# A change to a kernel

A Trainium2 kernel in Tile. Each change is traced through the code before it is run; then its result is given, and at the end why.

## The inputs

From the reference program:

~~~python
kernel_name = 'mk_gnn_resnorm_d1_gnn_r8_db2771'
_drawn_inputs = setup_inputs
def setup_inputs(seed: int=0):
    np.random.seed(seed)
    _w = jnp.asarray
    def _rec_inputs():
        import jax
        import jax.numpy as jnp
        _gk = jax.random.key(seed)
        x = -0.000202 + 1 * jax.random.normal(jax.random.fold_in(_gk, 1), (6250, 128), jnp.float32)
        _s = jax.random.randint(jax.random.fold_in(_gk, 2), (100000,), 0, 6250, jnp.int32)
        _d = jax.random.randint(jax.random.fold_in(_gk, 3), (100000,), 0, 6250, jnp.int32)
        _loop = jnp.arange(6250, dtype=jnp.int32)
        src = jnp.concatenate([_s, _d, _loop])
        dst = jnp.concatenate([_d, _s, _loop])
        _o = jnp.argsort(dst, stable=True)
        src = src[_o]
        dst = dst[_o]
        edge_attr_128 = -6.47781e-05 + 0.999943 * jax.random.normal(jax.random.fold_in(_gk, 11), (206250, 128), jnp.float32)
        return (x, src, dst, edge_attr_128)
    x, src, dst, edge_attr_128 = _rec_inputs()
    def _L0_gnn_setup():
        import jax, jax.numpy as jnp
        import numpy as np
        N_NODES = 6250
        N_EDGES = 200000
        DIM_H = 128
        N_HEADS = 8
        OUT_DIM = DIM_H // N_HEADS
        key = jax.random.key(seed)
        ks = jax.random.split(key, 7)
        scale = 1.0 / np.sqrt(DIM_H)
        return {'h': jax.random.normal(ks[0], (N_NODES, DIM_H), dtype=jnp.float32), 'edge_attr': jax.random.normal(ks[1], (N_EDGES, DIM_H), dtype=jnp.float32), 'WQ': jax.random.normal(ks[2], (DIM_H, DIM_H), dtype=jnp.float32) * scale, 'WK': jax.random.normal(ks[3], (DIM_H, DIM_H), dtype=jnp.float32) * scale, 'WV': jax.random.normal(ks[4], (DIM_H, DIM_H), dtype=jnp.float32) * scale, 'WE': jax.random.normal(ks[5], (DIM_H, DIM_H), dtype=jnp.float32) * scale, 'edge_index': jax.random.randint(ks[6], (2, N_EDGES), 0, N_NODES, dtype=jnp.int64)}
    _L0_gnn_all = _L0_gnn_setup()
    _L0_gnn_in = {k: v for k, v in _L0_gnn_all.items() if k in ('WQ', 'WK', 'WV', 'WE')}
    del _L0_gnn_all
    return {'x': x, 'src': src, 'dst': dst, 'edge_attr_128': edge_attr_128, 'L0_gnn_WQ': _L0_gnn_in['WQ'], 'L0_gnn_WK': _L0_gnn_in['WK'], 'L0_gnn_WV': _L0_gnn_in['WV'], 'L0_gnn_WE': _L0_gnn_in['WE']}
def setup_inputs(seed=0):
    import zlib
    import numpy as np
    out = dict(_drawn_inputs(seed))
    spreads = {}
    factors = {}
    for name, (base, spread) in spreads.items():
        noise = np.random.default_rng([zlib.crc32(name.encode()), seed]).standard_normal(out[name].shape)
        drawn = base * np.exp(spread * noise) if base else spread * noise
        out[name] = jnp.asarray(drawn.astype(out[name].dtype))
    for name, factor in factors.items():
        out[name] = (out[name] * factor).astype(out[name].dtype)
    return out
~~~

## The kernel

This version passes the check below.

~~~python
from contextlib import ExitStack
import concourse.bass as bass
import concourse.tile as tile
from concourse import mybir
from concourse.bass import ds
from concourse._compat import with_exitstack
F32 = mybir.dt.float32
I32 = mybir.dt.int32
BF16 = mybir.dt.bfloat16
U8 = mybir.dt.uint8
AF = mybir.ActivationFunctionType
ALU = mybir.AluOpType
AX = mybir.AxisListType
P = 128
N, E, D, H, DH = 6250, 206250, 128, 8, 16
NT = (E + P - 1) // P
EPAD = NT * P
B = 4
G = 4
HW = 64
HALF = 16
DRIFT = 24
LEFT, RIGHT = 1, 1
XC = LEFT + N + RIGHT
MW = D + H
CH = 8
GB = 13
XB = 12
LOCK = XB + 6
STEP = 3
GLEAD = 2
OHB = 3
TAIL = 8
NX = 7
LAST = NT - TAIL
QL = N // P
HEAD = 132
NG = (NT + G - 1) // G
AHEAD = 2
EB = 6
SLAG = 2
WT = 8
RC = 16
NJ = (NT + WT - 1) // WT
QW = 42
QP = 3
QROWS = QP * QW
QLOOK = 3
QREG = 16
COL0 = 26
COLP = (11,5)
COLN = 16
COLV = 70
COLL = 8
ROWB = 44
ROWR = 6
ROWN = 16
ROWL = 3
ROWW = 320
RING = 4096
MR = 3 * WT + 2
QR = 5
SUMS = 8
XT_AT = RING + P
NB = (N + P - 1) // P
def cut_batches():
    out, t = [], 0
    while t < NT:
        k = B
        if t >= NT - TAIL:
            k = 2 if NT - t > 3 else 1
        out.append(range(t, t + k))
        t += k
    return out
def column_tiles():
    batches = cut_batches()
    at = (COL0 + k * COLP[0] // COLP[1] for k in range(len(batches)))
    return [batches[b][-1] for b in at if b < len(batches) and batches[b][-1] < NT - TAIL - 4 * B]
def col_runs(v):
    n = len(column_tiles()) * (P - COLV, COLV)[v]
    return -(-n // (COLN * P))
def column_runs(srcT, v):
    import numpy as np
    cols = srcT.reshape(NT, P)[column_tiles()]
    cols = (cols[:, :P - COLV], cols[:, P - COLV:])[v].ravel()
    runs = np.zeros((col_runs(v) * P, COLN), cols.dtype)
    runs.ravel()[:len(cols)] = cols
    return np.ascontiguousarray(runs.reshape(col_runs(v), P, COLN).transpose(1, 0, 2).reshape(P, -1))
def row_tiles():
    batches = cut_batches()
    at = (ROWB + k * P // ROWR for k in range(len(batches)))
    return [batches[b][B - 2] for b in at if b < len(batches) and batches[b][-1] < NT - TAIL - 4 * B]
def row_runs():
    return -(-len(row_tiles()) * P // (ROWN * P))
def row_numbers(srcT):
    import numpy as np
    rows = srcT.reshape(NT, P)[row_tiles()].ravel()
    runs = np.zeros((row_runs() * P, ROWN), rows.dtype)
    runs.ravel()[:len(rows)] = rows
    return np.ascontiguousarray(runs.reshape(row_runs(), P, ROWN).transpose(1, 0, 2).reshape(P, -1))
def pair_of(t):
    return (t // (2 * G), t // G % 2) if t < LAST else (NT, 1)
def pair_start(k):
    return (2 * k * G * N + NT // 2) // NT - DRIFT
def window_start(t):
    k, half = pair_of(t)
    return QL * P + HW if k == NT else pair_start(k) + HALF * half
def q_built(j):
    return min(NB, (j * N // NJ + 3 * P - 1) // P)
@with_exitstack
def edge_attention(ctx: ExitStack, tc: tile.TileContext, x, xT, srcT, srcA, srcV, srcR, dstT, dstB, dst0, bnd, loB, onB, onQ, eaT,
                   wq, wkv, we, out, kv, qtab, qs, relD, relO):
    nc = tc.nc
    cp = ctx.enter_context(tc.tile_pool(name="const", bufs=1))
    xz = cp.tile([P, XC, 2], F32, name="xz")
    xT_sb = xz[:, :, 0]
    C0 = min(NT, HEAD)
    src_sb = [cp.tile([P, C0], I32, name="src0"), cp.tile([P, max(1, NT - C0)], I32, name="src1")]
    nc.sync.dma_start(src_sb[0], srcT[:, :C0])
    wkv_sb = cp.tile([D, 2 * D], F32, name="wkv_sb")
    nc.scalar.dma_start(wkv_sb, wkv)
    wq_sb = cp.tile([D, D], F32, name="wq_sb")
    we_sb = cp.tile([D, D], F32, name="we_sb")
    nc.scalar.dma_start(we_sb, we)
    nc.scalar.dma_start(wq_sb, wq)
    steps5 = cp.tile([MR, WT * HW], BF16, name="steps5")
    steps_q = cp.tile([QR, QROWS], BF16, name="steps_q")
    nc.sync.dma_start(steps_q, onQ)
    nc.sync.dma_start(steps5, onB)
    ones = cp.tile([P, 1], F32, name="ones")
    nc.vector.memset(ones, 1.0)
    minus = cp.tile([P, P], BF16, name="minus")
    iota_f = cp.tile([P, P], F32, name="iota_f")
    shift = cp.tile([P, 3 * P], F32, name="shift")
    ident = cp.tile([P, P], F32, name="ident")
    onehots = [cp.tile([P, 2, B, P], F32, name=f"onehot{i}") for i in range(OHB)]
    cnt_i = cp.tile([1, 1], I32, name="cnt_i")
    batches = cut_batches()
    nbat = len(batches)
    col_batches = [t // B for t in column_tiles()]
    row_batches = [t // B for t in row_tiles()]
    row_at = cp.tile([P, row_runs(), ROWN], I32, name="row_at")
    kv_flat = kv.rearrange("n f -> (n f)")
    col_at = [cp.tile([P, col_runs(v), COLN], I32, name=f"col_at{v}") for v in range(2)]
    def src_col(t):
        return src_sb[0][:, t:t + 1] if t < C0 else src_sb[1][:, t - C0:t - C0 + 1]
    with ExitStack() as fast:
        ip = fast.enter_context(tc.tile_pool(name="init", bufs=1))
        ep = fast.enter_context(tc.tile_pool(name="edges", bufs=EB))
        cuts = [XC * i // NX for i in range(NX + 1)]
        for i, (a, b) in enumerate(zip(cuts, cuts[1:])):
            st = ep.tile([P, CH * P], F32, name="ea")
            nc.sync.dma_start(st[:, :b - a], xT[:, a:b])
            if i % 2:
                nc.vector.tensor_copy(xT_sb[:, a:b], st[:, :b - a])
            else:
                nc.scalar.copy(xT_sb[:, a:b], st[:, :b - a])
        lo_sb = ip.tile([P, 2, 2], I32, name="lo_sb")
        nc.scalar.dma_start(lo_sb, loB.rearrange("(g p) h -> p g h", p=P))
        io_i = ip.tile([P, 3 * P], I32, name="io_i")
        nc.gpsimd.iota(io_i, pattern=[[1, 3 * P]], base=-P, channel_multiplier=-1)
        io2 = ip.tile([P, P], I32, name="io2")
        nc.gpsimd.iota(io2, pattern=[[1, P]], base=0, channel_multiplier=0)
        nc.vector.tensor_scalar(shift[:HW], io_i[:HW], 0, None, op0=ALU.is_equal)
        nc.vector.tensor_scalar(shift[HW:], io_i[HW:], HALF - HW, None, op0=ALU.is_equal)
        nc.vector.tensor_scalar(ident, io_i[:, P:2 * P], 0, None, op0=ALU.is_equal)
        nc.vector.tensor_scalar(minus, ident, -1.0, None, op0=ALU.mult)
        for h in range(2):
            for tl in onehots:
                nc.vector.memset(tl[:, h, :, HW - HW * h:P - HW * h], 0.0)
        nc.vector.tensor_copy(iota_f, io2)
        dB_sb = [ip.tile([P, WT * P], I32, name="dB_sb", bufs=1)]
        nc.scalar.dma_start(dB_sb[0][:min(P, NJ)], dstB[:min(P, NJ)])
        bnd_c = ip.tile([P, (NJ + P - 1) // P], I32, name="bnd_c")
        nc.scalar.dma_start(bnd_c, bnd[1:].rearrange("o (g p) -> p (o g)", p=P))
        starts = ip.tile([1, NJ], I32, name="starts")
        nc.scalar.dma_start(starts, dst0)
        bnd_r = ip.tile([1, NJ], I32, name="bnd_r")
        nc.scalar.dma_start(bnd_r, bnd[:1, :NJ])
        nc.vector.tensor_tensor(starts, starts, bnd_r, op=ALU.min)
        nc.vector.tensor_scalar(starts, starts, QP, None, op0=ALU.mult)
        third = ip.tile([P, 1], I32, name="third")
        nc.gpsimd.iota(third, pattern=[[0, 1]], base=0, channel_multiplier=21846)
        nc.vector.tensor_scalar(third, third, 16, None, op0=ALU.arith_shift_right)
        node = ip.tile([P, 1], F32, name="node")
        nc.vector.tensor_copy(node, third)
        cn = ip.tile([P, 16], F32, name="cn")
        nc.vector.memset(cn, 0.0)
        counts = []
        def count(rows, cl, vals, hi):
            nc.vector.tensor_scalar(cl, vals, 0.0, float(hi), op0=ALU.max, op1=ALU.min)
            nc.vector.tensor_tensor(cl, cl, vals, op=ALU.is_equal)
            nc.vector.tensor_reduce(cn[:rows, len(counts):len(counts) + 1], cl, axis=AX.X, op=ALU.add)
            counts.append(rows)
        def from_window(i):
            a, k = i * P, min(P, NJ - i * P)
            if i == len(dB_sb):
                dB_sb.append(ip.tile([P, WT * P], I32, name="dB_sb", bufs=1))
                nc.sync.dma_start(dB_sb[i][:k], dstB[a:a + k])
            yield
            d = dB_sb[i]
            w = ip.tile([P, 1], F32, name="wq0", bufs=2)
            nc.vector.tensor_tensor(w[:k], d[:k, :1], bnd_c[:k, i:i + 1], op=ALU.min)
            r = ip.tile([P, WT * P], BF16, name="relq", bufs=1)
            nc.vector.tensor_scalar(r[:k], d[:k], w[:k], None, op0=ALU.subtract)
            nc.sync.dma_start(relD[a:a + k, 0], r[:k])
            cl = ep.tile([P, CH * P], F32, name="ea")
            nc.vector.tensor_tensor(cl[:k], r[:k], r[:k], op=ALU.mult)
            r2 = ip.tile([P, WT * P], BF16, name="relq2", bufs=1)
            nc.scalar.copy(r2[:k], cl[:k])
            nc.sync.dma_start(relD[a:a + k, 1], r2[:k])
            yield
            v = ip.tile([P, WT * P], BF16, name="relv", bufs=1)
            nc.vector.tensor_tensor(v[:k], cl[:k], r2[:k], op=ALU.subtract)
            nc.sync.dma_start(relD[a:a + k, 2], v[:k])
            yield
            cl = ep.tile([P, CH * P], F32, name="ea")
            u = ip.tile([P, 2, WT * P], BF16, name="relo", bufs=1)
            nc.vector.tensor_tensor(u[:k, 0].rearrange("p (h e) -> p h e", h=2),
                                    d[:k].rearrange("p (h e) -> p h e", h=2),
                                    lo_sb[:k, i, :, None].to_broadcast([k, 2, WT * P // 2]), op=ALU.subtract)
            nc.sync.dma_start(relO[a:a + k, 0], u[:k, 0])
            nc.vector.tensor_tensor(cl[:k], u[:k, 0], u[:k, 0], op=ALU.mult)
            nc.scalar.copy(u[:k, 1], cl[:k])
            nc.sync.dma_start(relO[a:a + k, 1], u[:k, 1])
            yield
            v = ip.tile([P, WT * P], BF16, name="relv", bufs=1)
            nc.vector.tensor_tensor(v[:k], cl[:k], u[:k, 1], op=ALU.subtract)
            nc.sync.dma_start(relO[a:a + k, 2], v[:k])
            for rel, hi in ((r, QW - 1), (u[:, 0], HW - 1)):
                yield
                cl = ep.tile([P, CH * P], F32, name="ea")
                count(k, cl[:k], rel[:k], hi)
        def late_loads():
            if NT > C0:
                nc.sync.dma_start(src_sb[1], srcT[:, C0:])
        def count_inside():
            nc.vector.tensor_reduce(cn[:, :1], cn, axis=AX.X, op=ALU.add)
            pc = psT.tile([1, 1], F32, name="pc", tag="oT")
            nc.tensor.matmul(pc, cn[:, :1], ones, start=True, stop=True)
            nc.vector.tensor_copy(cnt_i, pc)
        gp = fast.enter_context(tc.tile_pool(name="gather", bufs=GB))
        wp = fast.enter_context(tc.tile_pool(name="work", bufs=3))
        rp = fast.enter_context(tc.tile_pool(name="rows", bufs=2))
        sp = fast.enter_context(tc.tile_pool(name="sums", bufs=7))
        psE = fast.enter_context(tc.tile_pool(name="psE", bufs=1, space=bass.MemoryType.PSUM))
        psQ = fast.enter_context(tc.tile_pool(name="psQ", bufs=1, space=bass.MemoryType.PSUM))
        psT = fast.enter_context(tc.tile_pool(name="psT", bufs=2, space=bass.MemoryType.PSUM))
        psA = fast.enter_context(tc.tile_pool(name="psA", bufs=2, space=bass.MemoryType.PSUM))
        psX = fast.enter_context(tc.tile_pool(name="psX", bufs=1, space=bass.MemoryType.PSUM))
        psM = fast.enter_context(tc.tile_pool(name="psM", bufs=1, space=bass.MemoryType.PSUM))
        rows5 = [cp.tile([MR, P], BF16, name=f"rows5{i}") for i in range(3)]
        for tl in rows5:
            nc.vector.memset(tl, 1.0)
        exp_p = psX.tile([P, B, H], F32, name="exp_p")
        def pair_bank(i, name, shape):
            pool, tag = ((psE, "eps"), (psT, "oT"), (psQ, "qps"), (psT, "oT"))[i % 4]
            return pool.tile(shape, F32, name=name, tag=tag)
        KB = 4
        def table(b0):
            st = ep.tile([P, CH * P], F32, name="ea").rearrange("p (k f) -> p k f", k=KB)
            blocks = range(b0, min(NB, b0 + KB))
            for b in blocks:
                n = min(P, N - b * P)
                ps = pair_bank(b, "kvacc", [P, 2 * D])
                made = nc.tensor.matmul(ps[:n], xT_sb[:, LEFT + b * P:LEFT + b * P + n], wkv_sb,
                                        start=True, stop=True)
                if b % 2:
                    nc.vector.tensor_copy(st[:n, b - b0, :], ps[:n])
                else:
                    nc.scalar.copy(st[:n, b - b0, :], ps[:n])
            full = [b for b in blocks if (b + 1) * P <= N]
            if full:
                nc.sync.dma_start(
                    kv[b0 * P:(b0 + len(full)) * P].rearrange("(b p) f -> p b f", p=P),
                    st[:, :len(full), :])
            if len(full) < len(blocks):
                b = blocks[-1]
                nc.sync.dma_start(kv[b * P:N], st[:N - b * P, b - b0, :])
                nc.sync.dma_start(kv[N:N + 1, :1], ones[:1])
            return made
        manual = []
        xbs, stores, norms, pending, ready, finished, loaded_x = {}, [], [], [], [], [], set()
        built, qwork, loaded, regs, rels = [], [], {}, [], {}
        def store_q(q, n, st):
            nc.sync.dma_start(qs[q * P * QP:(q * P + n) * QP].rearrange("(p s) f -> p s f", s=QP), st[:n])
            built.append(q)
        def q_parts(q):
            n = min(P, N - q * P)
            st = wp.tile([P, QP, D], BF16, name="qst", bufs=2)
            for i in range(QP):
                ps = psT.tile([P, D], F32, name="qrows", tag="oT")
                nc.tensor.matmul(ps[:n], xT_sb[:, LEFT + q * P:LEFT + q * P + n], wq_sb, start=True, stop=i == 0)
                for j in range(i):
                    nc.tensor.matmul(ps[:n], minus[:n, :n], st[:n, j, :], start=False, stop=j == i - 1)
                yield ps
                nc.scalar.copy(st[:n, i, :], ps[:n])
                if i < QP - 1:
                    yield ps
            store_q(q, n, st)
        def q_rows(q):
            n = min(P, N - q * P)
            ps = psT.tile([P, D], F32, name="qrows", tag="oT")
            nc.tensor.matmul(ps[:n], xT_sb[:, LEFT + q * P:LEFT + q * P + n], wq_sb, start=True, stop=True)
            yield ps
            st = wp.tile([P, QP, D], BF16, name="qst", bufs=2)
            r1 = wp.tile([P, D], F32, name="qr1", bufs=2)
            yield nc.vector.tensor_copy(st[:n, 0, :], ps[:n])
            yield nc.vector.tensor_tensor(r1[:n], ps[:n], st[:n, 0, :], op=ALU.subtract)
            yield nc.vector.tensor_copy(st[:n, 1, :], r1[:n])
            yield nc.vector.tensor_tensor(st[:n, 2, :], r1[:n], st[:n, 1, :], op=ALU.subtract)
            store_q(q, n, st)
        def build_q(until, now):
            while qwork or (now is not False and len(built) < until):
                if not qwork:
                    qwork.append((q_parts if manual else q_rows)(len(built)))
                if next(qwork[0], None) is None:
                    qwork.pop()
                if not now:
                    break
        def load_q(j):
            if j >= NJ or j in loaded:
                return
            if j % QREG == 0:
                regs[:] = nc.values_load_multi_w_load_instructions(
                    starts[0:1, j:min(NJ, j + QREG)], engines=(mybir.EngineType.SP,),
                    min_val=0, max_val=(N - QW) * QP,
                    skip_runtime_bounds_check_because="starts are bounded by bnd")[1]
            loaded[j] = wp.tile([QROWS, D], BF16, name="qw", bufs=QLOOK + 2)
            nc.sync.dma_start(loaded[j], qs[ds(regs[j % QREG], QROWS), :])
        rows_q = [cp.tile([QR, WT * P], BF16, name=f"rows_q{i}") for i in range(3)]
        for tl in rows_q:
            nc.vector.memset(tl, 1.0)
        def load_rel(c):
            if c < NJ and c not in rels:
                rels[c] = rows_q[c % 3]
                nc.sync.dma_start(rels[c][:3], relD[c])
        chunks, aggs, sums, st8, expanded = {}, {}, {}, {}, {}
        ohs, ohTs = {}, {}
        def load_chunk(c):
            if c in chunks or c * CH >= NT:
                return
            n = min(CH, NT - c * CH) * P
            tl = ep.tile([P, CH * P], F32, name="ea")
            nc.sync.dma_start(tl[:, :n], eaT[:, c * CH * P:c * CH * P + n])
            chunks[c] = tl
        def ea_tiles(t, n):
            load_chunk(t // CH)
            j = t % CH * P
            return chunks[t // CH][:, j:j + n * P]
        def lag(b):
            return max(STEP, 12 - (b - LOCK) // 32)
        col_tiles, xz_bytes = {}, xz.rearrange("p n z -> p (n z)").bitcast(U8)
        used = [0]
        copied, projected = [0, 0], []
        share = [P - COLV, COLV]
        ahead, read, at_hand = [[], []], [0, 0], [None, None]
        def addresses(v):
            while len(ahead[v]) < 2 and read[v] < len(col_batches) * share[v]:
                r = read[v] // COLN
                read[v] += COLN
                ahead[v].append(nc.values_load_multi_w_load_instructions(
                    col_at[v][r % P:r % P + 1, r // P],
                    engines=((mybir.EngineType.Activation, mybir.EngineType.DVE)[v],),
                    min_val=XT_AT + 8 * LEFT - 4, max_val=XT_AT + 8 * (LEFT + N - 1),
                    skip_runtime_bounds_check_because="edges name nodes")[1])
        def column(at, n, dt):
            at = at.with_bounds(min_val=XT_AT + 8 * LEFT - 4, max_val=XT_AT + 8 * (LEFT + N - 1),
                                guaranteed_mod_val=0, out_of_modulus=4)
            return xz_bytes[:, ds(at - XT_AT, n)].bitcast(dt)
        def due(b, v, part):
            n = int((b + part - 1 - COL0 + COLL) * COLP[1] * share[v] / COLP[0] + 1e-6) // (1 + v) * (1 + v)
            return min(n, len(col_batches) * share[v])
        def copy(v):
            c, (k, i) = copied[v] % COLN, divmod(copied[v], share[v])
            if c == 0:
                addresses(v)
                at_hand[v] = ahead[v].pop(0)
            copied[v] += 1 + v
            if k not in col_tiles:
                col_tiles[k] = wp.tile([P, P], F32, name="xcol", bufs=6)
            to, at = col_tiles[k], at_hand[v]
            if v:
                i += share[0]
                nc.vector.tensor_tensor(to.bitcast(I32)[:, i:i + 2], column(at[c], 8, I32),
                                        column(at[c + 1], 8, I32), op=ALU.bitwise_or)
            else:
                nc.scalar.copy(to[:, i:i + 1], column(at[c], 4, F32))
        def columns(b, part=1.0):
            while copied[0] < due(b, 0, part):
                copy(0)
        def run(b, part):
            left = due(b, 1, part) - copied[1]
            if left >= COLN // 2 or 0 < left == len(col_batches) * share[1] - copied[1]:
                for i in range(COLN // 2):
                    if i == COLN // 4:
                        yield
                    if copied[1] < len(col_batches) * share[1]:
                        copy(1)
        row_tile, row_done, row_reg = {}, [0], [None]
        row_total = len(row_batches) * P
        def load_single(b, part):
            due = min(int((b + part - ROWB + ROWL) * ROWR) + P, row_total)
            while row_done[0] < due:
                k, i = divmod(row_done[0], P)
                c = row_done[0] % ROWN
                if c == 0:
                    r = row_done[0] // ROWN
                    row_reg[0] = nc.values_load_multi_w_load_instructions(
                        row_at[r % P:r % P + 1, r // P], engines=(mybir.EngineType.SP,),
                        min_val=0, max_val=(N - 1) * 2 * D, skip_runtime_bounds_check_because="edges name nodes")[1]
                if k not in row_tile:
                    row_tile[k] = rp.tile([P, ROWW], F32, name="rowkv")
                nc.sync.dma_start(row_tile[k][i:i + 1, :2 * D + 1], kv_flat[ds(row_reg[0][c], 2 * D + 1)][None, :])
                row_done[0] += 1
        def place_rows(b):
            if b in row_batches:
                nc.scalar.copy(gathered[b][:, B - 2, :], row_tile.pop(row_batches.index(b))[:, :2 * D])
        def project_columns(b):
            if b not in col_batches:
                return
            g = gathered[b]
            k = col_batches.index(b)
            pk = psT.tile([P, 2 * D], F32, name="colkv", tag="oT")
            nc.tensor.matmul(pk, col_tiles.pop(k), wkv_sb, start=True, stop=True)
            projected.append((g, pk))
        def place_columns():
            while projected:
                g, pk = projected.pop()
                nc.scalar.copy(g[:, B - 1, :], pk)
        def gather(b, made=None):
            rows, f = (x, D) if b < XB else (kv[:N], 2 * D)
            g = gp.tile([P, B, 2 * D], F32, name="kvrows")
            for i, t in enumerate(batches[b]):
                if b in col_batches and i == B - 1 or b in row_batches and i == B - 2:
                    continue
                k = min(P, (E - t * P + 63) // 64 * 64)
                if k < P:
                    nc.vector.memset(g[k:, i, :], 0.0)
                ins = nc.gpsimd.indirect_dma_start(
                    out=g[:k, i, :f], out_offset=None, in_=rows,
                    in_offset=bass.IndirectOffsetOnAxis(ap=src_col(t)[:k], axis=0))
                if i == 0 and b >= LOCK:
                    made = expanded[b - lag(b)]
                if i == 0 and made is not None:
                    tc.add_manual_dep(ins.ins, made.ins.name,
                                      mybir.DependencyInfo(mybir.DependencyClass.Sync, mybir.DependencyReason.DATA),
                                      reason="gathers keep to TensorE's pace")
            return g
        def project(g, n):
            pt = psT.tile([P, B, P], F32, name="xtps", tag="oT")
            for i in range(n):
                nc.tensor.transpose(pt[:, i, :], g[:, i, :D], ident)
            xgT = wp.tile([P, B, P], F32, name="xgT", tag="kq", bufs=2)
            nc.scalar.copy(xgT[:, :n], pt[:, :n])
            for i in range(0, n, 2):
                k = min(2, n - i)
                pk = pair_bank(i // 2, "kvps", [P, 2, 2 * D])
                for j in range(k):
                    nc.tensor.matmul(pk[:, j, :], xgT[:, i + j, :], wkv_sb, start=True, stop=True)
                nc.scalar.copy(g[:, i:i + k, :], pk[:, :k, :])
        def pairs(b):
            return 2 if b % 2 == 0 and b + 1 < nbat and batches[b + 1][-1] < LAST else 1
        def load_rows(c):
            if c < NJ and c not in rows_in:
                rows_in.add(c)
                nc.sync.dma_start(rows5[c % 3][:3 * WT], relO[c].rearrange("r (t e) -> (r t) e", t=WT))
        marks, rows_in = {}, set()
        def stage_0(b):
            if b in ohs:
                return
            t0, n, k = batches[b][0], len(batches[b]), pairs(b)
            m = psT.tile([P, 2 * B, HW], F32, name="marks", tag="oT")
            n_ = n if k == 1 else 2 * B
            i0 = t0 % WT
            nc.tensor.matmul(m[:, :n_].rearrange("p t w -> p (t w)"), rows5[t0 // WT % 3],
                             steps5[:, i0 * HW:(i0 + n_) * HW], start=True, stop=True)
            oh = onehots[used[0] % OHB]
            used[0] += 1
            h = pair_of(t0)[1]
            for i in range(k):
                ohs[b + i] = oh[:, h + i]
            marks[b] = m, oh, h, n, k
        def mark(b):
            if b not in marks:
                return
            m, oh, h, n, k = marks.pop(b)
            base = oh[:, h, :n, HW * h:HW * h + HW]
            if k == 2:
                (p_, *dims) = [list(x) for x in base.ap]
                base = bass.AP(tensor=base.tensor, offset=base.offset, ap=[p_, [B * P + HW, 2], *dims])
                m = m.rearrange("p (k b) w -> p k b w", k=2)
            else:
                m = m[:, :n]
            nc.scalar.activation(base, m, AF.Relu)
        marks_t = {}
        def stage_0t(b):
            if b in marks_t or b in ohTs:
                return
            t0, n = batches[b][0], len(batches[b])
            m = psM.tile([QROWS, B * P], F32, name="marks_t")
            for i in range(0, n * P, WT * P - t0 % WT * P):
                e0 = (t0 * P + i) % (WT * P)
                w = min(n * P - i, WT * P - e0)
                nc.tensor.matmul(m[:, i:i + w], steps_q, rels[(t0 * P + i) // (WT * P)][:, e0:e0 + w], start=True, stop=True)
            marks_t[b] = m, n
        def mark_t(b):
            if b not in marks_t:
                return
            m, n = marks_t.pop(b)
            ohTs[b] = wp.tile([QROWS, B * P], BF16, name="onehotT", bufs=4)
            nc.scalar.activation(ohTs[b][:, :n * P], m[:, :n * P], AF.Relu)
        def stage_a(b, g):
            t0, n = batches[b][0], len(batches[b])
            if b < XB:
                project(g, n)
            ohT = ohTs.pop(b)
            pq = psQ.tile([P, B, D], F32, name="qps")
            for i in range(n):
                expanded[b] = nc.tensor.matmul(pq[:, i, :], ohT[:, i * P:i * P + P], loaded[t0 // WT],
                                               start=True, stop=True)
            pe = psE.tile([P, B, D], F32, name="eps")
            ea = ea_tiles(t0, n)
            for i in range(n):
                nc.tensor.matmul(pe[:, i, :], ea[:, i * P:i * P + P], we_sb, start=True, stop=True)
            st8[b] = [n, g, pq, pe]
        def products(b):
            n, g, pq, pe = st8[b]
            t0 = wp.tile([P, B, D], F32, name="kq", bufs=2)
            nc.vector.tensor_tensor(t0[:, :n], g[:, :n, :D], pq[:, :n], op=ALU.mult)
            yield
            nc.vector.tensor_tensor(t0[:, :n], t0[:, :n], pe[:, :n], op=ALU.mult)
            st8[b] = [n, g, t0]
        def scores(b):
            n, g, t0 = st8[b]
            sc = wp.tile([P, B, H], F32, name="sc")
            nc.vector.tensor_reduce(sc[:, :n], t0[:, :n].rearrange("p b (h d) -> p b h d", h=H),
                                    axis=AX.X, op=ALU.add)
            yield
            nc.vector.tensor_scalar(sc[:, :n], sc[:, :n], -20.0, 20.0, op0=ALU.max, op1=ALU.min)
            st8[b] = [n, g, sc]
        def weigh(b):
            n, g, sc = st8[b]
            nc.scalar.activation(exp_p[:, :n], sc[:, :n], AF.Exp, scale=0.25)
            m = wp.tile([P, B, MW], F32, name="msg")
            nc.scalar.activation(m[:, :n, D:], sc[:, :n], AF.Exp, scale=0.25)
            st8[b] = [n, g, m]
        def windows(q):
            return [(k, pair_start(k) - q * P) for k in range(min(NT, LAST + 2 * G - 1) // (2 * G))
                    if -HW - HALF < pair_start(k) - q * P < P]
        def add_windows(ps, q, first, stop):
            parts = windows(q)
            for i, (k, s) in enumerate(parts):
                nc.tensor.matmul(ps, shift[:, P - s:2 * P - s], sums[k // 2][:, k % 2],
                                 start=first and i == 0, stop=stop and i == len(parts) - 1)
        fins = {}
        def finish(q):
            ps = psT.tile([P, MW], F32, name="finps", tag="oT")
            add_windows(ps, q, True, True)
            if q % 2 == 0:
                fins[q] = sp.tile([P, 2, MW], F32, name="fin", bufs=2)
            fin = fins[q - q % 2]
            nc.scalar.copy(fin[:, q % 2], ps)
            if q % 2:
                q -= 1
                pending.append(layernorm(nc, sp, fins.pop(q), xbs.pop(q), out, q, 2, stores))
        def messages(b):
            n, g, m = st8[b]
            nc.vector.tensor_tensor(
                m[:, :n, :D].rearrange("p b (h d) -> p b h d", h=H),
                g[:, :n, D:].rearrange("p b (h d) -> p b h d", h=H),
                exp_p[:, :n, :, None].to_broadcast([P, n, H, DH]), op=ALU.mult)
        def stage_c(b):
            (n, g, m), oh = st8.pop(b), ohs.pop(b)
            for i in range(n):
                t = batches[b][i]
                k, half = pair_of(t)
                q = t * N // NT // P
                if q % 2 == 0 and q < NB and q not in loaded_x:
                    loaded_x.add(q)
                    xbs[q] = load_x(nc, sp, x, q, min(2, NB - q))
                final = k == NT
                u = k if final else k // 2
                first = u not in aggs
                if first:
                    aggs[u] = psA.tile([P, 2, MW], F32, name="agg")
                    if final:
                        add_windows(aggs[u][:, 0], QL, True, False)
                tail = k == NT if t == NT - 1 else pair_of(t + 1)[0] != k
                nc.tensor.matmul(aggs[u][:, 0 if final else k % 2], oh[:, i, :], m[:, i, :],
                                 start=not final and t % (2 * G) == 0, stop=tail)
                if tail and final:
                    norms.extend(late + pending)
                    late.clear()
                    pending.clear()
                    while norms:
                        fill()
                    norms.append(layernorm(nc, sp, aggs.pop(u)[:, :1], xbs.pop(QL), out, QL, 1, stores))
                elif tail and (k % 2 == 1 or t == LAST - 1):
                    sums[u] = sp.tile([P, 2, MW], F32, name="sum", bufs=SUMS)
                    nc.scalar.copy(sums[u][:, :k % 2 + 1], aggs.pop(u)[:, :k % 2 + 1])
                    while len(finished) < QL and all(v // 2 <= u for v, _ in windows(len(finished))):
                        ready.append(len(finished))
                        finished.append(u)
        gathered = {b: gather(b) for b in range(2)}
        for b0 in range(0, NB, KB):
            made = table(b0)
            if b0 < 4 * KB:
                a = XC * b0 // (4 * KB)
                nc.vector.memset(xz[:, a:XC * (b0 + KB) // (4 * KB), 1], 0.0)
            if b0 == 2 * KB:
                load_chunk(0)
            for b in range(len(gathered), min(XB, nbat)):
                if (b - 2 if b < 5 else b) * KB > b0:
                    break
                gathered[b] = gather(b, made=made)
        assert len(gathered) == min(XB, nbat)
        window = from_window(0)
        for _ in range(5):
            next(window)
        build_q(q_built(QLOOK + 2), True)
        nc.sync.dma_start(row_at, srcR.rearrange("p (r c) -> p r c", c=ROWN))
        nc.vector.tensor_scalar(row_at, row_at, 2 * D, None, op0=ALU.mult)
        for v in range(2):
            nc.sync.dma_start(col_at[v], (srcA, srcV)[v].rearrange("p (r c) -> p r c", c=COLN))
            nc.vector.tensor_scalar(col_at[v], col_at[v], 8, XT_AT + 8 * LEFT, op0=ALU.mult, op1=ALU.add)
        odd = col_at[1].rearrange("p r (c z) -> p (r c) z", z=2)[:, :, 1]
        nc.vector.tensor_scalar(odd, odd, 4, None, op0=ALU.subtract)
        load_rel(0)
        load_rel(1)
        load_rows(0)
        load_rows(1)
        for j in range(QLOOK):
            load_q(j)
        def fill(rows=True):
            if qwork and rows and not manual:
                build_q(0, False)
            elif norms and next(norms[0], None) is None:
                norms.pop(0)
        held, late = [], []
        for b in range(nbat + 4):
            on = b < nbat
            if b >= XB and not manual:
                manual.append(fast.enter_context(tc.manual_schedule()))
            held += [(b + SLAG, store) for store in stores]
            stores.clear()
            if held and (held[0][0] <= b or b >= nbat):
                held.pop(0)[1]()
            if b < nbat:
                load_chunk(batches[b][0] // CH + EB - 3)
                if batches[b][0] % WT == 0:
                    load_rows(batches[b][0] // WT + 1)
                    load_rel(batches[b][0] // WT + 2)
                load_q(batches[b][0] // WT + QLOOK)
                g = gathered.pop(b)
                if b == min(XB, nbat - 1):
                    late_loads()
                if b in (12, 13):
                    next(window, None)
                if b == 14:
                    for _ in window:
                        pass
                    window = from_window(1) if NJ > P else iter(())
                    next(window, None)
                if b >= 20 and b % 4 == 0:
                    next(window, None)
                if b == 0:
                    for u in range(min(2, nbat)):
                        stage_0t(u)
                        mark_t(u)
                stage_a(b, g)
                if b + GLEAD < nbat and b + GLEAD not in gathered:
                    gathered[b + GLEAD] = gather(b + GLEAD)
            norms.extend(late)
            late[:] = pending
            pending.clear()
            if b >= nbat:
                norms.extend(late)
                late.clear()
            made = products(b - 1) if 0 <= b - 1 < nbat else iter(())
            summed = scores(b - 2) if 0 <= b - 2 < nbat else iter(())
            if on and b >= XB:
                load_single(b, 0.5)
            next(made, None)
            for _ in run(b, 0.5) if on else ():
                fill(False)
            fill(False)
            next(made, None)
            next(summed, None)
            for _ in run(b, 1.0) if on else ():
                fill()
            fill()
            fill()
            next(summed, None)
            if 0 <= b - 3 < nbat:
                messages(b - 3)
            place_columns()
            if manual:
                build_q(0, False)
            if 0 <= b - 1 < nbat:
                stage_0(b - 1)
            if b + 2 < nbat:
                stage_0t(b + 2)
            mark(b - 1)
            if b + 2 < nbat:
                mark_t(b + 2)
            if 0 <= b - 2 < nbat:
                weigh(b - 2)
            if b < nbat:
                columns(b)
            for _ in range(len(ready) if b >= nbat - 2 else 1):
                if ready:
                    finish(ready.pop(0))
            if b == min(60, nbat):
                count_inside()
            if 0 <= b - 3 < nbat:
                stage_c(b - 3)
            if b < nbat:
                load_single(b, 1.0)
                project_columns(b + GLEAD)
                place_rows(b + GLEAD)
                build_q(q_built(min(NJ - 1, batches[b][0] // WT + QLOOK + 2)), True)
                if manual:
                    build_q(q_built(min(NJ - 1, batches[min(nbat - 1, b + 6)][0] // WT + QLOOK + 2)), None)
                elif not qwork and len(built) < q_built(
                        min(NJ - 1, batches[min(nbat - 1, b + 3)][0] // WT + QLOOK + 2)):
                    qwork.append(q_rows(len(built)))
                    next(qwork[0])
            if b == min(80, nbat + 1):
                inside = nc.values_load(cnt_i[0:1, 0:1], min_val=0, max_val=2 * EPAD,
                                        skip_runtime_bounds_check_because="two counts of EPAD edges")
        assert not ready and len(finished) == QL
        norms.extend(late + pending)
        while norms:
            fill()
        for store in [f for _, f in held] + stores:
            store()
    with tc.If(inside != 2 * E):
        any_order(tc, x, xT_sb, srcT, dstT, eaT, wq_sb, we_sb, iota_f, out, kv, qtab)
@with_exitstack
def any_order(ctx, tc, x, xT_sb, srcT, dstT, eaT, wq_sb, we_sb, iota_f, out, kv, qtab):
    nc = tc.nc
    ap = ctx.enter_context(tc.tile_pool(name="any", bufs=1))
    lp = ctx.enter_context(tc.tile_pool(name="anyl", bufs=2))
    ps1 = ctx.enter_context(tc.tile_pool(name="anyps", bufs=2, space=bass.MemoryType.PSUM))
    for b in range(NB):
        n = min(P, N - b * P)
        ps = ps1.tile([P, D], F32, name="qtps")
        nc.tensor.matmul(ps[:n], xT_sb[:, LEFT + b * P:LEFT + b * P + n], wq_sb, start=True, stop=True)
        st = lp.tile([P, D], F32, name="qts")
        nc.scalar.copy(st[:n], ps[:n])
        nc.sync.dma_start(qtab[b * P:b * P + n], st[:n])
    acc = ap.tile([P, NB, MW], F32, name="acc")
    nc.vector.memset(acc, 0.0)
    with tc.For_i(0, NT, 1) as t:
        ea = lp.tile([P, P], F32, name="aea")
        nc.sync.dma_start(ea, eaT[:, ds(t * P, P)])
        si = lp.tile([P, 1], I32, name="asi")
        nc.sync.dma_start(si, srcT[:, ds(t, 1)])
        di = lp.tile([P, 1], I32, name="adi")
        nc.sync.dma_start(di, dstT[:, ds(t, 1)])
        df = lp.tile([P, 1], F32, name="adf")
        nc.vector.tensor_copy(df, di)
        qi = lp.tile([P, 1], I32, name="aqi")
        nc.vector.tensor_scalar(qi, df, 0.0, None, op0=ALU.max)
        g = lp.tile([P, 2 * D], F32, name="ag")
        nc.gpsimd.indirect_dma_start(out=g[:], out_offset=None, in_=kv,
                                     in_offset=bass.IndirectOffsetOnAxis(ap=si[:, 0:1], axis=0))
        gq = lp.tile([P, D], F32, name="agq")
        nc.gpsimd.indirect_dma_start(out=gq[:], out_offset=None, in_=qtab,
                                     in_offset=bass.IndirectOffsetOnAxis(ap=qi[:, 0:1], axis=0))
        pe = ps1.tile([P, D], F32, name="aeps")
        nc.tensor.matmul(pe, ea, we_sb, start=True, stop=True)
        nc.vector.tensor_tensor(gq, gq, g[:, :D], op=ALU.mult)
        nc.vector.tensor_tensor(gq, gq, pe, op=ALU.mult)
        sc = lp.tile([P, H], F32, name="asc")
        nc.vector.tensor_reduce(sc, gq.rearrange("p (h d) -> p h d", h=H), axis=AX.X, op=ALU.add)
        nc.vector.tensor_scalar(sc, sc, -20.0, 20.0, op0=ALU.max, op1=ALU.min)
        m = lp.tile([P, MW], F32, name="amsg")
        nc.scalar.activation(m[:, D:], sc, AF.Exp, scale=0.25)
        nc.vector.tensor_tensor(m[:, :D].rearrange("p (h d) -> p h d", h=H),
                                g[:, D:].rearrange("p (h d) -> p h d", h=H),
                                m[:, D:, None].to_broadcast([P, H, DH]), op=ALU.mult)
        dq = lp.tile([P, NB], F32, name="adq")
        nc.vector.tensor_scalar(dq, iota_f[:, :NB], -float(P), df, op0=ALU.mult, op1=ALU.add)
        oh = lp.tile([P, NB, P], F32, name="aoh", bufs=1)
        nc.vector.tensor_tensor(oh, iota_f[:, None, :].to_broadcast([P, NB, P]),
                                dq[:, :, None].to_broadcast([P, NB, P]), op=ALU.is_equal)
        for b0 in range(0, NB, 3):
            k = min(3, NB - b0)
            pa = ps1.tile([P, 3, MW], F32, name="aagg")
            for b in range(k):
                nc.tensor.matmul(pa[:, b, :], oh[:, b0 + b, :], m, start=True, stop=True)
            nc.vector.tensor_tensor(acc[:, b0:b0 + k, :], acc[:, b0:b0 + k, :], pa[:, :k, :], op=ALU.add)
    for b in range(NB):
        stores = []
        for _ in layernorm(nc, lp, acc[:, b:b + 1, :], load_x(nc, lp, x, b, 1), out, b, 1, stores):
            pass
        stores[0]()
def load_x(nc, sp, x, q, k):
    n = min(P, N - q * P)
    xb = sp.tile([P, k, D], F32, name="xb", bufs=2)
    nc.sync.dma_start(xb[:n], x[q * P:q * P + (k - 1) * P + n].rearrange("(b p) f -> p b f", p=n))
    return xb
def layernorm(nc, sp, agg, xb, out, q, k, stores):
    n = min(P, N - q * P)
    def new(name, *w):
        return sp.tile([P, k, *w], F32, name=name, bufs=2)
    rz, h, st, mv, v, y, vh, w = (new(*a) for a in (
        ("rz", H), ("h", D), ("st", 6), ("mv", 2), ("v", 1), ("y", 1), ("vh", 1), ("w", 1)))
    vec = nc.vector
    yield vec.tensor_scalar(rz[:n], agg[:n, :, D:], 1e-6, None, op0=ALU.add)
    yield vec.reciprocal(rz[:n], rz[:n])
    yield vec.tensor_tensor(h[:n].rearrange("p b (h d) -> p b h d", h=H),
                            agg[:n, :, :D].rearrange("p b (h d) -> p b h d", h=H),
                            rz[:n, :, :, None].to_broadcast([n, k, H, DH]), op=ALU.mult)
    yield vec.tensor_tensor(h[:n], h[:n], xb[:n], op=ALU.add)
    for i in range(k):
        yield vec.bn_stats(st[:n, i], h[:n, i])
    for i in range(k):
        yield vec.bn_aggr(mv[:n, i], st[:n, i])
    yield vec.tensor_scalar(v[:n], mv[:n, :, 1:2], 1e-5, None, op0=ALU.add)
    yield vec.tensor_scalar(y[:n].bitcast(I32), v[:n].bitcast(I32), -0.5, float(0x5F3759DF),
                            op0=ALU.mult, op1=ALU.add)
    yield vec.tensor_scalar(vh[:n], v[:n], -0.5, None, op0=ALU.mult)
    for _ in range(3):
        yield vec.tensor_tensor(w[:n], y[:n], y[:n], op=ALU.mult)
        yield vec.tensor_tensor(w[:n], w[:n], vh[:n], op=ALU.mult)
        yield vec.scalar_tensor_tensor(y[:n], w[:n], 1.5, y[:n], op0=ALU.add, op1=ALU.mult)
    for i in range(k):
        yield vec.tensor_scalar(h[:n, i], h[:n, i], mv[:n, i, 0:1], y[:n, i], op0=ALU.subtract, op1=ALU.mult)
    stores.append(lambda: nc.sync.dma_start(
        out[q * P:q * P + (k - 1) * P + n].rearrange("(b p) f -> p b f", p=n), h[:n]))
def on_rows():
    import ml_dtypes
    import numpy as np
    j = np.arange(HW, dtype=np.float32)
    c = 1 - j * j
    hi = c.astype(ml_dtypes.bfloat16)
    rows = np.zeros((3 * WT + 2, WT, HW), ml_dtypes.bfloat16)
    for t in range(WT):
        rows[t, t], rows[WT + t, t], rows[2 * WT + t, t] = 2 * j, -1, -1
    rows[3 * WT], rows[3 * WT + 1] = hi, c - hi.astype(np.float32)
    return rows.reshape(-1, WT * HW)
def on_rows_q():
    import ml_dtypes
    import numpy as np
    j = (np.arange(QROWS) // QP).astype(np.float32)
    c = 1 - j * j
    hi = c.astype(ml_dtypes.bfloat16)
    return np.stack([2 * j, -np.ones_like(j), -np.ones_like(j), hi.astype(np.float32),
                     c - hi.astype(np.float32)]).astype(ml_dtypes.bfloat16)
def kernel(x, src, dst, edge_attr_128, L0_gnn_WQ, L0_gnn_WK, L0_gnn_WV, L0_gnn_WE):
    import numpy as np
    import concourse.bacc as bacc
    from concourse.bass_utils import run_bass_kernel_spmd
    x = np.ascontiguousarray(x)
    src, dst, ea = np.asarray(src), np.asarray(dst), np.asarray(edge_attr_128)
    xT = np.zeros((D, XC), x.dtype)
    xT[:, LEFT:LEFT + N] = x.T
    srcT = np.zeros(EPAD, src.dtype)
    srcT[:E] = src
    dstT = np.full(EPAD, -1, dst.dtype)
    dstT[:E] = dst
    eaT = np.zeros((D, EPAD), ea.dtype)
    eaT[:, :E] = ea.T
    arrays = {
        "x": x,
        "xT": xT,
        "srcT": np.ascontiguousarray(srcT.reshape(NT, P).T),
        "srcA": column_runs(srcT, 0),
        "srcV": column_runs(srcT, 1),
        "srcR": row_numbers(srcT),
        "dstT": np.ascontiguousarray(dstT.reshape(NT, P).T),
        "dstB": np.concatenate([dstT, np.full(NJ * WT * P - EPAD, -1, dst.dtype)]).reshape(NJ, WT * P),
        "dst0": np.ascontiguousarray(dstT[None, ::WT * P]),
        "bnd": np.broadcast_to(
            np.array([min(N, P * q_built(j)) - QW for j in range((NJ + P - 1) // P * P)], np.int32),
            (2, (NJ + P - 1) // P * P)).copy(),
        "loB": np.array([window_start(min(g, NG - 1) * G) for g in range((NJ + P - 1) // P * P * 2)],
                        np.int32).reshape(-1, 2),
        "onB": on_rows(),
        "onQ": on_rows_q(),
        "eaT": eaT,
        "wq": np.ascontiguousarray(L0_gnn_WQ),
        "wkv": np.ascontiguousarray(np.concatenate([np.asarray(L0_gnn_WK), np.asarray(L0_gnn_WV)], 1)),
        "we": np.ascontiguousarray(L0_gnn_WE),
    }
    nc = bacc.Bacc("TRN2", target_bir_lowering=False, num_devices=1, dynamic_dma_scratch_size=RING)
    args = {k: nc.dram_tensor(k, a.shape, mybir.dt.from_np(a.dtype), kind="ExternalInput").ap()
            for k, a in arrays.items()}
    args["out"] = nc.dram_tensor("out", (N, D), F32, kind="ExternalOutput").ap()
    args["kv"] = nc.dram_tensor("kv", (N + 1, 2 * D), F32, kind="Internal").ap()
    args["qs"] = nc.dram_tensor("qs", (N * QP, D), BF16, kind="Internal").ap()
    args["relO"] = nc.dram_tensor("relO", (NJ, 3, WT * P), BF16, kind="Internal").ap()
    args["relD"] = nc.dram_tensor("relD", (NJ, 3, WT * P), BF16, kind="Internal").ap()
    args["qtab"] = nc.dram_tensor("qtab", (N, D), F32, kind="Internal").ap()
    with tile.TileContext(nc) as tc:
        edge_attention(tc, **args)
    r = run_bass_kernel_spmd(nc, [arrays], core_ids=[0])
    return r.results[0]["out"]
~~~

## The check

Each version is built for the chip and then run in the instruction-level simulator with its race detector on. The run must end, and the outputs must be finite and agree with the reference within bounds. A version can fail by a data race, a semaphore race, a deadlock, NaN or inf, wrong values, a read of memory that it has not written, or a refusal by the build. The simulator fills memory that was never written with NaN and refuses most reads of bytes that still belong to an earlier tile. Tile gives a tile its slot at its first write; tiles of one tag take their slots in the order in which the code first writes them, while other ready work may be reordered; a deadlock over slots is found when the kernel is built. The race detector takes semaphore waits and drains, with what follows from them, as order. Queue order serves between TensorE's matmuls and transposes, except in the row-tile case below; on another engine it does not order a compute instruction's write after an earlier compute instruction's read, whatever the distance. It also counts as data races, when nothing orders them, two engines on one PSUM bank and 32-partition quadrant, reads included; two matmuls from different row tiles of one tiling mode into one bank and quadrant; and two Pool instructions in which different Q7 cores both read or both write the same 16 partitions, the cores being counted from each operand's start partition. A wait on an engine's compute instruction covers its earlier compute instructions. Most reads of SBUF or PSUM bytes last written under another tensor's name are refused, padding included.

## Change 1, to the kernel above

~~~diff
--- before.py
+++ after.py
@@ -48,9 +48,9 @@
 QLOOK = 3
 QREG = 16
 COL0 = 26
-COLP = (11,5)
+COLP = (2, 1)
 COLN = 16
-COLV = 70
+COLV = 76
 COLL = 8
 ROWB = 44
 ROWR = 6
~~~

### Trace

1. The diff has two hunks in one place.
   - `COLP` goes from (11,5) to (2,1). It feeds `column_tiles`, `col_batches` and `due`, so it sets which batches take their last tile from SBUF columns.
   - `COLV` goes from 70 to 76. It sets `share`, the host splits in `column_runs`, the shape of `col_at`, and which columns of an `xcol` tile each engine writes.

2. Counts. NT = 1612. Batches 0..400 hold four tiles each, then sizes 2,2,2,1,1 follow, so nbat = 406. The condition 4b+3 < 1588 gives b ≤ 396. The column batches are 26, 28, ..., 396, which is 186 of them. `share` = [52, 76].

3. Do the host tables still fit their tiles? `col_runs(0)` = ceil(9672/2048) = 5, and `col_runs(1)` = ceil(14136/2048) = 7. The host and the kernel call the same functions, so the shapes agree. `col_at1` grows by 64 bytes per partition. The sum of the pools is about 219,050 bytes against 229,376 − 4,224 = 225,152, leaving about 6 KB, so space is not the problem.

4. Is the Vector copy legal with the new split? It writes `to.bitcast(I32)[:, i:i + 2]` with i = 52 + an even number. `share[1]` = 76 is even, so a pair never straddles two tiles. A pair starts at an even c, so c+1 ≤ 15 stays inside the run of 16 registers. The odd entries carry the −4 from `odd`, matching their even position in the flat list. Bounds and alignment hold.

5. Does ScalarE finish its 52 columns in time? `columns(b)` loops `while copied[0] < due(b, 0, part)`, with no cap. `project_columns(b + GLEAD)` needs tile k at b = 24+2k. Then `due` = (b−18)·26 = 52(k+3), against 52(k+1) needed. This side is two tiles early at every k.

6. Does VectorE finish its 76? `run` is not a while loop. When `left >= COLN // 2`, it does `for i in range(COLN // 2)`, eight calls of `copy(1)`, each adding 2 to `copied[1]`. One run therefore advances 16 columns at most. The main loop calls it twice per batch, with parts 0.5 and 1.0, so the cap is 32 columns per batch. Demand is 76 per two batches, or 38 per batch. The earlier constants asked for 70·5/11 = 31.8, just under the cap.

7. First trips.
   - At b = 18, `due` is at most 0, so nothing is copied.
   - At b = 19, part 0.5 gives int(19) rounded to 18, left 18, and 16 are copied. Part 1.0 gives 38, left 22, and the total becomes 32.
   - At b = 20, `due` is 56 (57 rounded) and then 76; left is 24 and then 28, and the total becomes 64.
   
   From there both runs always fire, so after batch b's runs `copied[1]` = 32(b−18).

8. Middle trips, against the pop of tile k at b = 24+2k: available 192+64k, needed 76(k+1).
   - k = 0: 192 against 76.
   - k = 9 (b = 42): 768 against 760, enough.
   - k = 10 (b = 44): 832 against 836, short by 4.
   
   The first 760 belong to tiles 0..9, so tile 10 has 72 of its 76 Vector columns. Its columns 52+72 = 124..127 are unwritten. The deficit then grows by 12 per tile.

9. Does anything fill or guard those four columns? `project_columns(46)` runs `nc.tensor.matmul(pk, col_tiles.pop(k), wkv_sb, ...)`, reading the whole [P, P] tile as the stationary operand. No memset touches `xcol`. Its pop also removes the tile from the dictionary, so the next `copy(1)` finds `k not in col_tiles` and makes another tile. The missing columns are never written under the name that the matmul reads.

10. What is in those bytes? `xcol` has `bufs=6`, and tile 10 is the eleventh of the tag, so its slot was used by an earlier tile whose columns 124..127 were written. The simulator refuses most reads of bytes that still belong to an earlier tile.

11. Could slots deadlock first at the build? Near the pop, real tiles k..k+3 are open at most, plus one leftover tile created by a late `copy(1)`, so five of six. Each real tile ends at its matmul, which precedes the creation of the tile three later. No cycle appears. The last trip near b = 396 only widens the shortfall.

12. Weighing: legality, table sizes and ScalarE's pace all hold. The Vector side's fixed 32 columns per batch against 38 demanded is certain on every schedule, since it is in the emitted program. The forecast is a refused read at the matmul for batch 46, of columns 124..127 of an `xcol` tile. Wrong values would follow only if that read were allowed.

Verdict before the run: it reads memory that it has not written, or goes out of bounds (chance of passing: 3 in 100).

### Result

The version read memory that it had not written, or went out of bounds.

~~~text
RuntimeError: Attempt to read data for sbuf tensor xcol_6501 (id: 386) accessed memory that's potentially conflicting with
  - xcol_3722 (line 381, id: 298)
~~~

## Trying a fix

Step 8 found this shortfall. By steps 9 and 10, the refused read of xcol_6501 fits the matmul on an incomplete xcol tile, whose slot bytes still belong to xcol_3722. The repair must let run supply 38 Vector columns per batch instead of 32.

~~~diff
--- before.py
+++ after.py
@@ -393,5 +393,5 @@
             left = due(b, 1, part) - copied[1]
             if left >= COLN // 2 or 0 < left == len(col_batches) * share[1] - copied[1]:
-                for i in range(COLN // 2):
+                for i in range(left // 2):
                     if i == COLN // 4:
                         yield
~~~

Both left and each step of copied[1] are even, so a run reaches its due exactly: 18 and 20 columns alternate. At the pop of tile k, 76(k+3) exist against 76(k+1), capped at 14136. No more than four xcol tiles are open against six slots, and each run keeps its one yield. The PSUM slots at the steady spacing of two batches are the remaining risk, a small one, since that spacing occurred before. Chance of passing: 88 in 100.

The patched version passed the check.

The run confirms that `left // 2` closes the Vector shortfall and that no slot or PSUM fault was behind it; the patched version was not run on a chip. It cures the fault, adds no order, and keeps both changed constants. It gives up the fixed ceiling of 16 columns per run: at the steady pace a run copies 18 or 20 columns, 8 before its yield and 10 or 12 after it. Lowering `COLV` to 64 would match the old cap, but would take back part of the change.

## Why change 1 failed

The deciding rule is the check's: most reads of bytes that still belong to an earlier tile are refused, and a matmul's stationary operand is such a read here. Before the change no wait or memset protected the pop in `project_columns`, only the lead that `COLL` gives in `due` and the margin of demand under the cap: 70·5/11 ≈ 31.8 columns per batch against 32. A chip would also be harmed: stale columns give other nodes' keys and values to those edges (not run).

The trace in hindsight. The forecast was right, by the real cause. Steps 6 to 8 decided it, and their counts hold on recount. Step 4 is false in "matching their even position in the flat list": `[:, :, 1]` selects the odd positions, which `at[c + 1]` reads. Step 1 is false in "two hunks": the diff is one hunk with two changed constants. Step 5 is false in "at every k" as a count: `due` is capped at 186·52 = 9672, so ScalarE's count is one tile ahead of the need at k = 184 and equal to it at k = 185, though tile 185 is complete at b = 390 and popped at b = 394. The failing version ran as far as the refused read and the patched version passed, so neither space nor a slot deadlock stood in the way.

To carry over. When a change raises the demand on work spread over loop trips, compare the new rate with the hard cap per trip of each engine's copier, and find the first consumer that reads before the producer's count reaches it.
